# A change to a kernel

A Trainium2 kernel in Tile. Each change is traced through the code before it is run; then its result is given, and at the end why.

## The inputs

From the reference program:

~~~python
kernel_name = 'mk_gnn_preln_d1_gnn_r8_08bc4e'
_drawn_inputs = setup_inputs
def setup_inputs(seed: int=0):
    np.random.seed(seed)
    _w = jnp.asarray
    def _rec_inputs():
        import jax
        import jax.numpy as jnp
        _gk = jax.random.key(seed)
        x = -0.0003713 + 1 * jax.random.normal(jax.random.fold_in(_gk, 1), (12500, 128), jnp.float32)
        _s = jax.random.randint(jax.random.fold_in(_gk, 2), (200000,), 0, 12500, jnp.int32)
        _d = jax.random.randint(jax.random.fold_in(_gk, 3), (200000,), 0, 12500, jnp.int32)
        _loop = jnp.arange(12500, dtype=jnp.int32)
        src = jnp.concatenate([_s, _d, _loop])
        dst = jnp.concatenate([_d, _s, _loop])
        _o = jnp.argsort(dst, stable=True)
        src = src[_o]
        dst = dst[_o]
        edge_attr_48 = -4.21973e-05 + 0.999841 * jax.random.normal(jax.random.fold_in(_gk, 12), (412500, 48), jnp.float32)
        return (x, src, dst, edge_attr_48)
    x, src, dst, edge_attr_48 = _rec_inputs()
    def _L0_gnn_setup():
        import jax, jax.numpy as jnp
        import numpy as np
        N_NODES = 12500
        N_EDGES = 200000
        NODE_DIM = 128
        EDGE_DIM = 48
        GLOBAL_DIM = 64
        N_GRAPHS = 64
        HIDDEN = 256
        key = jax.random.key(seed)
        ks = jax.random.split(key, 9)
        nodes = jax.random.normal(ks[0], (N_NODES, NODE_DIM), dtype=jnp.float32)
        edges = jax.random.normal(ks[1], (N_EDGES, EDGE_DIM), dtype=jnp.float32)
        edge_index = jax.random.randint(ks[2], (2, N_EDGES), 0, N_NODES, dtype=jnp.int64)
        batch = jnp.sort(jax.random.randint(ks[3], (N_NODES,), 0, N_GRAPHS, dtype=jnp.int64))
        graph_globals = jax.random.normal(ks[4], (N_GRAPHS, GLOBAL_DIM), dtype=jnp.float32)
        in_dim = NODE_DIM + EDGE_DIM + GLOBAL_DIM
        s1 = 1.0 / np.sqrt(in_dim)
        s2 = 1.0 / np.sqrt(HIDDEN)
        W1 = jax.random.uniform(ks[5], (in_dim, HIDDEN), minval=-s1, maxval=s1, dtype=jnp.float32)
        b1 = jax.random.uniform(ks[6], (HIDDEN,), minval=-s1, maxval=s1, dtype=jnp.float32)
        W2 = jax.random.uniform(ks[7], (HIDDEN, NODE_DIM), minval=-s2, maxval=s2, dtype=jnp.float32)
        b2 = jax.random.uniform(ks[8], (NODE_DIM,), minval=-s2, maxval=s2, dtype=jnp.float32)
        return {'nodes': nodes, 'edges': edges, 'edge_index': edge_index, 'batch': batch, 'graph_globals': graph_globals, 'W1': W1, 'b1': b1, 'W2': W2, 'b2': b2}
    _L0_gnn_all = _L0_gnn_setup()
    _L0_gnn_in = {k: v for k, v in _L0_gnn_all.items() if k in ('graph_globals', 'W1', 'b1', 'W2', 'b2')}
    del _L0_gnn_all
    return {'x': x, 'src': src, 'dst': dst, 'edge_attr_48': edge_attr_48, 'L0_gnn_graph_globals': _L0_gnn_in['graph_globals'], 'L0_gnn_W1': _L0_gnn_in['W1'], 'L0_gnn_b1': _L0_gnn_in['b1'], 'L0_gnn_W2': _L0_gnn_in['W2'], 'L0_gnn_b2': _L0_gnn_in['b2']}
def setup_inputs(seed=0):
    import zlib
    import numpy as np
    out = dict(_drawn_inputs(seed))
    spreads = {}
    factors = {'L0_gnn_b1': 4.149}
    for name, (base, spread) in spreads.items():
        noise = np.random.default_rng([zlib.crc32(name.encode()), seed]).standard_normal(out[name].shape)
        drawn = base * np.exp(spread * noise) if base else spread * noise
        out[name] = jnp.asarray(drawn.astype(out[name].dtype))
    for name, factor in factors.items():
        out[name] = (out[name] * factor).astype(out[name].dtype)
    return out
~~~

## The kernel

This version passes the check below. Parts that the changes do not touch are left out, as marked.

~~~python
from contextlib import ExitStack
from itertools import groupby
import concourse.bass as bass
import concourse.tile as tile
from concourse import mybir
from concourse.bass import ds
from concourse._compat import with_exitstack
from concourse.masks import make_identity
F32 = mybir.dt.float32
I32 = mybir.dt.int32
AF = mybir.ActivationFunctionType
OP = mybir.AluOpType
AX = mybir.AxisListType
ET = mybir.EngineType
PSUM = bass.MemoryType.PSUM
P = 128
EPS = 1e-5
T = 6
CE = P * T
CG = 4
GE = CG * CE
GI = 11
IE = GI * GE
IN = 1024
BN = 512
R = 4
RZ = 2
DF = 3
GSTEP = 93
BACK = 46
WIN = 186
V = 28
ROW = 320
LEAD = 24
NV = 32
SLOTS = [(1, 6), (2, 7), (3, 8), (4, 9), (5,), (10, 11)]
NS = len(SLOTS)
HI = 64
def pieces(g):
    a = GSTEP * g - BACK if g < GI else IN - BACK
    out = []
    for bank, lo, hi in ((0, 0, BN), (1, BN, 2 * BN), (0, 2 * BN, 3 * BN)):
        s, e = max(a, lo), min(a + WIN, hi)
        if s < e:
            out.append((bank, s - lo, s - a, e - s))
    return out
class Flow:
    def __init__(self, nc, tc):
        self.nc, self.tc = nc, tc
        self.of = {"PE": nc.tensor, "ACT": nc.scalar, "DVE": nc.vector, "POOL": nc.gpsimd, "SP": nc.sync}
        self.seq = []
        self.at = None
    def op(self, eng, name, reads, writes, emit, dma=False, late=None):
        self.seq.append(dict(eng=eng, name=name, r=tuple(reads), w=tuple(writes), emit=emit, dma=dma, it=self.at, late=late or {}))
    def chain(self, eng, name, reads, writes, *fns):
        for n, fn in enumerate(fns):
            self.op(eng, f"{name}.{n}", reads, writes, lambda i, fn=fn: [fn()])
    def order(self, loop):
# ... lines 59 to 62 left out
        self.body, self.ahead = {}, {e: {} for e in self.of}
# ... lines 64 to 71 left out
        before = None
        for o in self.seq:
            e, known = o["eng"], knows[o["eng"]]
            def learn(d):
                for k, v in d["knew"].items():
                    known[k] = max(known.get(k, -1), v)
                known[domain(d)] = max(known.get(domain(d), -1), d["n"])
# ... lines 79 to 113 left out
        waited = {d["name"] for o in self.seq for d in o["waits"]}
        waited |= {n for w in self.body.values() for n, _ in w} | {n for w in self.ahead.values() for n in w}
        made, self.sem, self.rank = {}, {}, {}
        for o in self.seq:
# ... lines 118 to 121 left out
            if key not in made:
                made[key] = [self.tc.alloc_semaphore(key.replace(".", "_")), 0]
# ... lines 124 to 128 left out
        for w in self.body.values():
            for n, back in w:
                self.extra[n] = max(self.extra[n], 1 - (self.at_lo[n] - back))
    def at_name(self, name, it):
        if not hasattr(self, "index"):
            self.index = {}
        if len(self.index) == 0:
            for o in self.seq:
                self.index.setdefault((o["name"], o["it"]), []).append(o)
        return [o for o in self.index.get((name, it), []) if "knew" in o]
    def unit(self, name):
        return 16 if self.first[name]["dma"] else 1
    def prepare(self, eng):
        for n, k in sorted(self.extra.items()):
            if k and self.first[n]["eng"] == eng:
                self.of[eng].sem_inc(self.sem[n], k * self.unit(n))
    def emit(self, o, waits, i):
        eng = self.of[o["eng"]]
# ... lines 147 to 157 left out
    def value(self, d):
        return (self.rank[d["name"], d["count"]] + self.extra[d["name"]]) * self.unit(d["name"])
    def straight(self, some):
        for o in some:
            self.emit(o, [(d["name"], self.sem[d["name"]], self.value(d)) for d in o["waits"]], o["it"])
    def run(self):
        lo, hi = self.loop
# ... lines 165 to 170 left out
        self.straight([o for o in start if o["eng"] != "PE"])
        regs = {}
        for o in body:
            for n, back in self.body.get(o["name"], []):
                u = self.unit(n)
                key = (o["eng"], u, (self.at_lo[n] - lo - back + self.extra[n]) * u)
                if key not in regs:
                    r = self.of[o["eng"]].alloc_register(f"w_{o['eng']}_{len(regs)}")
                    self.of[o["eng"]].reg_mov(r, key[2] + lo * u)
                    regs[key] = r
        def ahead(e):
            for n, c in sorted(self.ahead[e].items()):
                self.of[e].wait_ge(self.sem[n], (self.rank[n, c] + self.extra[n]) * self.unit(n))
        def repeat(o, i):
            waits = []
            for n, back in self.body.get(o["name"], []):
                u = self.unit(n)
                waits.append((n, self.sem[n], regs[(o["eng"], u, (self.at_lo[n] - lo - back + self.extra[n]) * u)]))
            self.emit(o, waits, i)
        def count(e):
            for (f, u, _), r in regs.items():
                if e == f:
                    self.of[e].reg_add(r, r, u)
        others = [e for e in self.of if e != "PE"]
        for e in others:
            ahead(e)
        every = {o["name"] for o in self.seq if o["it"] == hi}
        with nc.Fori(lo, hi + 1, 1, engines=[self.of[e].engine for e in others]) as i:
            for e in others:
                mine = [o for o in body if o["eng"] == e]
                for always, some in groupby(mine, lambda o: o["name"] in every):
                    with ExitStack() as last:
                        if not always:
                            last.enter_context(self.of[e].If(i < hi))
                        for o in some:
                            repeat(o, i)
            for e in others:
                count(e)
        own = [o for o in body if o["eng"] == "PE"]
        cut = [o["name"] for o in own].index(self.mark)
        with nc.Fori(0, hi - lo + 2, 1, engines=[nc.tensor.engine]) as j:
            with nc.tensor.If(j > 0):
                for o in own[cut:]:
                    repeat(o, None)
                count("PE")
            with nc.tensor.If(j < 1):
                self.straight([o for o in start if o["eng"] == "PE"])
                ahead("PE")
            with nc.tensor.If(j < hi - lo + 1):
                for brief, some in groupby(own[:cut], lambda o: o["name"] in self.brief):
                    some = list(some)
                    if not brief:
                        for o in some:
                            repeat(o, None)
                        continue
                    with nc.tensor.If(j > 0):
                        for o in some:
                            repeat(o, None)
                    with nc.tensor.Else():
                        for o in some:
                            repeat(dict(o, emit=self.brief[o["name"]]), None)
        self.straight(end)
def general(tc, x, dst, edge_attr, graph_globals, W1, b1, W2, b2, out):
    nc = tc.nc
    N, D = x.shape
    E, DE = edge_attr.shape
    G = graph_globals.shape[1]
    H = W1.shape[1]
    NCH = -(-E // CE)
    NFULL = E // CE
    TAIL = E - NFULL * CE
    TP = TAIL // T
    NB = -(-NCH // P)
    NH = H // P
    WA = 64
    with tc.tile_pool(name="any", bufs=1) as ap, tc.tile_pool(name="ps_any", bufs=1, space=PSUM) as pp:
        ident = ap.tile([P, P], F32, name="g_ident")
        make_identity(nc, ident)
        iota = ap.tile([P, WA], F32, name="g_iota")
        nc.gpsimd.iota(iota, pattern=[[1, WA]], base=0, channel_multiplier=0, allow_small_or_imprecise_dtypes=True)
        eps = ap.tile([P, 1], F32, name="g_eps")
        nc.vector.memset(eps, EPS)
        aggT = ap.tile([DE, N + WA], F32, name="g_agg")
        nc.vector.memset(aggT, 0.0)
        rel = ap.tile([P, NCH, T], F32, name="g_rel")
        lo_row = ap.tile([1, NB * P], I32, name="g_lo")
        hi_row = ap.tile([1, NB * P], I32, name="g_hi")
        for b in range(NB):
            rows = min(P, NCH - b * P)
            full = min(P, NFULL - b * P)
            di = ap.tile([P, CE], I32, name="g_di")
# ... lines 262 to 269 left out
            df = ap.tile([P, CE], F32, name="g_df")
            nc.vector.tensor_copy(df[:rows], di[:rows])
            sp = ap.tile([P, 2], F32, name="g_sp")
# ... lines 273 to 276 left out
            for s, row in ((0, lo_row), (1, hi_row)):
                pr = pp.tile([1, P], F32, name="g_pr")
# ... lines 279 to 281 left out
            for t in range(T):
                pt = pp.tile([P, P], F32, name="g_pt")
                nc.tensor.transpose(pt[:, :rows], dv[:rows, t, :], ident[:rows, :rows])
                nc.scalar.copy(rel[:, b * P:b * P + rows, t], pt[:, :rows])
        def windows(ev, rv, c):
# ... lines 287 to 289 left out
            r = ap.tile([P, T], F32, name="g_r")
            nc.vector.tensor_scalar(r, rv, float(WA), None, OP.add)
            with tc.For_i(lo, hi + 1, WA) as at:
                at = nc.s_assert_within(at, 0, N - 1, skip_runtime_bounds_check_because="at most hi")
                nc.vector.tensor_scalar(r, r, float(-WA), None, OP.add)
                oh = ap.tile([P, T, WA], F32, name="g_oh")
                nc.vector.tensor_tensor(oh, iota[:, None, :].to_broadcast([P, T, WA]),
                                        r[:, :, None].to_broadcast([P, T, WA]), OP.is_equal)
                ps = pp.tile([DE, WA], F32, name="g_ps")
# ... lines 299 to 301 left out
        with tc.For_i(0, NFULL, 1) as c:
            e = ap.tile([P, T * DE], F32, name="g_e")
            nc.sync.dma_start(e, edge_attr[ds(c * CE, CE)].rearrange("(p t) d -> p (t d)", t=T))
            windows(e, rel[:, ds(c, 1), :].rearrange("p c t -> p (c t)"), ds(c, 1))
        if TAIL:
            e = ap.tile([P, T * DE], F32, name="g_e")
# ... lines 308 to 310 left out
        w1h = ap.tile([D, H], F32, name="g_w1h")
        w1a = ap.tile([DE, H], F32, name="g_w1a")
        w1u = ap.tile([G, H], F32, name="g_w1u")
        w2 = ap.tile([P, NH, D], F32, name="g_w2")
        b1_sb = ap.tile([P, NH], F32, name="g_b1")
        u = ap.tile([G, 1], F32, name="g_u")
        b2_sb = ap.tile([P, D], F32, name="g_b2")
        bias = ap.tile([P, NH], F32, name="g_bias")
# ... lines 319 to 326 left out
        pb = pp.tile([P, NH], F32, name="g_pb")
# ... lines 328 to 330 left out
        def rows_of(v, a, m):
            return (v[a:a + m] if isinstance(a, int) else v[ds(a, m)])
        def mlp(a, m):
            xt = ap.tile([P, D], F32, name="g_x")
            nc.sync.dma_start(xt[:m], rows_of(x, a, m))
            st = ap.tile([P, 6], F32, name="g_st")
            mv = ap.tile([P, 2], F32, name="g_mv")
            nc.vector.bn_stats(st[:m], xt[:m])
            nc.vector.bn_aggr(mv[:m], st[:m])
            sc = ap.tile([P, 1], F32, name="g_sc")
            sh = ap.tile([P, 1], F32, name="g_sh")
# ... lines 342 to 344 left out
            xn = ap.tile([P, D], F32, name="g_xn")
            nc.scalar.activation(xn[:m], xt[:m], AF.Relu, bias=sh[:m], scale=sc[:m])
            pt = pp.tile([P, P], F32, name="g_pt")
            nc.tensor.transpose(pt[:, :m], xn[:m], ident[:m, :m])
            hT = ap.tile([P, P], F32, name="g_hT")
            nc.scalar.copy(hT[:, :m], pt[:, :m])
            ag = ap.tile([DE, P], F32, name="g_ag")
            av = aggT[:, a:a + m] if isinstance(a, int) else aggT[:, ds(a, m)]
            nc.vector.tensor_scalar(ag[:, :m], av, 0.0, None, OP.add)
            hid = ap.tile([P, NH, P], F32, name="g_hid")
            for k in range(NH):
                ph = pp.tile([P, P], F32, name="g_ph")
# ... lines 357 to 359 left out
            po = pp.tile([P, D], F32, name="g_po")
            for k in range(NH):
                nc.tensor.matmul(po[:m], hid[:, k, :m], w2[:, k], start=(k == 0), stop=(k == NH - 1))
            ot = ap.tile([P, D], F32, name="g_ot")
# ... lines 364 to 384 left out
):
    nc = tc.nc
    N, D = x.shape
    E, DE = edge_attr.shape
    G = graph_globals.shape[1]
    H = W1.shape[1]
    NH = H // P
    NIT = E // IE
    NCH = -(-E // CE)
    NFULL = E // CE
    TAIL = E - NFULL * CE
    TP = TAIL // T
    NG = -(-NCH // CG)
    NB = -(-NCH // P)
    RC = NCH - (NIT * GI + 1) * CG
    RN = N - NIT * IN
# ... lines 401 to 403 left out
    flag = ctx.enter_context(tc.tile_pool(name="flag", bufs=1))
    bad = flag.tile([1, 1], I32)
    sbufs = ExitStack()
    const = sbufs.enter_context(tc.tile_pool(name="const", bufs=1))
    psum = sbufs.enter_context(tc.tile_pool(name="psum", bufs=1, space=PSUM))
    def bank(name):
        return psum.tile([P, BN], F32, name=name)
    S = [bank("s0"), bank("s1")]
    agg = [bank("ax"), bank("ay")]
    pt = bank("pt")
    ph = [bank("ph0"), bank("ph1")]
    po = bank("po")
    lead = const.tile([P, LEAD], F32)
    wide = [const.tile([P, len(p) * CG, ROW], F32, name=f"e{s}") for s, p in enumerate(SLOTS)]
    e = [w[:, :, :T * DE] for w in wide]
    rel = const.tile([P, T, ((NIT + 1) * GI + 1) * CG], F32)
    off = const.tile([P, (NIT + 1) * GI + 1], F32)
    worst = const.tile([P, 3], F32)
    far = const.tile([P, 1], F32)
    farm = const.tile([P, 1], F32)
    rel_i = const.tile([P, GI, q], F32)
    off_i = const.tile([P, GI], F32)
    oh = [const.tile([P, len(p) * q, V], F32, name=f"oh{s}") for s, p in enumerate(SLOTS)]
    pl = [const.tile([P, len(p), WIN], F32, name=f"pl{s}") for s, p in enumerate(SLOTS[:-1])]
# ... lines 428 to 430 left out
    pln = const.tile([P, WIN], F32)
    plf = const.tile([P, WIN], F32)
    ssf = const.tile([P, 2, DE], F32)
    ss = [const.tile([P, len(p), DE], F32, name=f"ss{s}") for s, p in enumerate(SLOTS)]
    two = (("a", R), ("b", R), ("r", RZ))
    RR = [r for _, r in two]
    xt = [const.tile([P, r, D], F32, name=f"x{k}") for k, r in two]
    xb = [const.tile([P, r, D], F32, name=f"xb{k}") for k, r in two]
    xn = [const.tile([P, r, D], F32, name=f"xn{k}") for k, r in two]
    hT = [const.tile([P, r, P], F32, name=f"ht{k}") for k, r in two]
    ag = [const.tile([P, r, P], F32, name=f"ag{k}") for k, r in (("s", R), ("r", RZ))]
    hid = [const.tile([P, NH, r, P], F32, name=f"hid{k}") for k, r in two]
    ot = [const.tile([P, r, D], F32, name=f"ot{k}") for k, r in two]
    st = [const.tile([P, r, 6], F32, name=f"st{k}") for k, r in two]
    sm = [const.tile([P, 4, r], F32, name=f"sm{k}") for k, r in two]
    sc = [const.tile([P, r], F32, name=f"sc{k}") for k, r in two]
    sh = [const.tile([P, r], F32, name=f"sh{k}") for k, r in two]
    hold = [const.tile([P, max(NIT - 1, n) * R * D], F32, name=f"hold{k}") for k, n in (("a", -(-(NB + DF) * CE // (R * D))), ("b", 0))]
    ssr = const.tile([P, 2, DE], F32)
    w1h = const.tile([D, H], F32)
    w1a = const.tile([P, H], F32)
    w1u = const.tile([G, H], F32)
    w2 = const.tile([P, NH, D], F32)
    b1_sb = const.tile([P, NH], F32)
    u = const.tile([G, 1], F32)
    b2_sb = const.tile([P, D], F32)
    bias = const.tile([P, NH], F32)
    ident = const.tile([P, P], F32)
    iota_v = const.tile([P, V], F32)
    iota_w = const.tile([P, WIN], F32)
    eps = const.tile([P, 1], F32)
    zero = const.tile([P, 1], F32)
    base = const.tile([P, NIT + 1, GI], F32)
    nmod_i = const.tile([P, 1], I32)
    nmod = const.tile([P, 1], F32)
    m4 = const.tile([P, P // CG], F32)
    a4 = const.tile([P, CG], F32)
    aq = const.tile([P, CG, NV], F32)
    di = [hold[0][:, b * CE:(b + 1) * CE].bitcast(I32) for b in range(NB)]
    df = [hold[0][:, (NB + k) * CE:(NB + k + 1) * CE] for k in range(DF)]
    fc = [const.tile([P, 1], F32, name=f"fc{k}") for k in range(NB)]
    mf = [const.tile([P, P // CG], F32, name=f"mf{k}") for k in range(NB)]
    vv = const.tile([P, NB * P // CG], F32)
    wcol = const.tile([P, 1], F32)
    wmax = const.tile([1, 1], F32)
    f = Flow(nc, tc)
    op = f.op
    A, B, Z = 0, 1, 2
    def dma(eng, name, reads, writes, dst_ap, src_ap):
        def emit(i):
            with nc.allow_non_contiguous_dma(reason="small pieces"):
                return [f.of[eng].dma_start(dst_ap(i) if callable(dst_ap) else dst_ap, src_ap(i) if callable(src_ap) else src_ap)]
        op(eng, name, reads, writes, emit, dma=True)
    def load_dst(b):
        rows = min(P, NCH - b * P)
        full = min(P, NFULL - b * P)
        d = di[b]
        k = f"di{b}"
        dma("SP", f"ld{b}", [], [k], d[:full], dst[b * P * CE:(b * P + full) * CE].rearrange("(c e) -> c e", e=CE))
        if full < rows:
            n = CE // TAIL
            dma("SP", f"ld{b}r", [], [k + "r"], d[full:rows, :n * TAIL].rearrange("a (n e) -> a n e", e=TAIL),
                dst[None, None, E - TAIL:E].to_broadcast([1, n, TAIL]))
            dma("SP", f"ld{b}s", [], [k + "s"], d[full:rows, n * TAIL:], dst[None, E - TAIL:E - TAIL + CE - n * TAIL])
    def span(ap, i, a, n):
        return ap[ds(a(i), n)] if not isinstance(i, int) else ap[a(i):a(i) + n]
    def load_e(s, j, only=None):
        for k, g in enumerate(SLOTS[s]):
            if only not in (None, k):
                continue
            dma("SP", f"le{s}.{k}", [], [f"e{s}.{k}"], e[s][:, k * CG:(k + 1) * CG],
                lambda i, g=g: span(edge_attr, i, lambda i: (i + j) % NIT * IE + g * GE, GE).rearrange("(c p t) d -> p c (t d)", p=P, t=T))
    FULL = NFULL - (NIT * GI + 1) * CG
    def load_rest():
        at = (NIT * GI + 1) * GE
        dma("SP", "lez", [], ["e0.0", "e0.1"], e[0][:, :FULL], edge_attr[at:at + FULL * CE].rearrange("(c p t) d -> p c (t d)", p=P, t=T))
        dma("SP", "lezt", [], ["e0.1", "ezt"], e[0][:TP, FULL], edge_attr[E - TAIL:E].rearrange("(p t) d -> p (t d)", t=T))
    def rows_of(ap, i, a, m, r):
        return span(ap, i, a, m * r).rearrange("(p r) d -> p (r d)", r=r)
    def load_x(k, a, m=P, eng="ACT"):
        r = RR[k]
        dv = xt[k].rearrange("p r d -> p (r d)")
        q = m - m % 16
        dma(eng, f"lx{k}", [], [f"x{k}"], dv[:q], lambda i: rows_of(x, i, a, q, r))
        if q < m:
            dma(eng, f"lx{k}t", [], [f"x{k}t"], dv[q:m], lambda i: rows_of(x, i, lambda i: a(i) + q * r, m - q, r))
    def store(k, a, m=P, eng="SP"):
        r = RR[k]
        dv = ot[k].rearrange("p r d -> p (r d)")
        q = m - m % 16
        dma(eng, f"so{k}", [f"ot{k}"], [], lambda i: rows_of(out, i, a, q, r), dv[:q])
        if q < m:
            dma(eng, f"so{k}t", [f"ot{k}"], [], lambda i: rows_of(out, i, lambda i: a(i) + q * r, m - q, r), dv[q:m])
    flat = base.rearrange("p i g -> p (i g)")
    def dst_shape(b):
        rows = min(P, NCH - b * P)
        return rows, min(P // CG, NG - b * P // CG), b * P // CG
    def dst_1(b):
        rows, n, g0 = dst_shape(b)
        d = di[b]
        k = f"di{b}"
        src = [k] + ([k + "r", k + "s"] if b == NB - 1 else [])
        op("DVE", f"fc{b}", src, [f"fc{b}"], lambda i: [nc.vector.tensor_copy(fc[b][:rows], d[:rows, 0:1])])
        k = b % DF
        op("DVE", f"df{b}", src + [f"fc{b}"], [f"df{k}"], lambda i: [
            nc.vector.tensor_scalar(df[k][:rows], d[:rows], fc[b][:rows], (V - 1) / 2, OP.subtract, OP.subtract)])
        op("DVE", f"mf{b}", [f"fc{b}", "m4"], [f"mf{b}"], lambda i: [nc.vector.tensor_scalar(mf[b][:rows], m4[:rows], fc[b][:rows], None, OP.mult)])
    def dst_2(b):
# ... lines 539 to 544 left out
        for t0 in range(0, T, 3):
# ... lines 546 to 549 left out
            op("ACT", f"cd{b}.{t0}", [key], [f"rel{b}.{t0}"], lambda i, t0=t0, pv=pv: [nc.scalar.copy(rv[:, t0:t0 + 3], pv[:, :, :rows])])
    def dst_3(bk, key, some):
        g0 = some[0] * (P // CG)
        n = min(NG, (some[-1] + 1) * (P // CG)) - g0
        vs = [f"vv{b}" for b in some]
        op("DVE", f"vv{some[0]}", [key, "base"], vs, lambda i: [
            nc.vector.tensor_tensor(vv[:, g0:g0 + n], bk[:, g0:g0 + n], flat[:, g0:g0 + n], OP.subtract)])
        op("DVE", f"of{some[0]}x", vs + ["nmod"], [f"off{b}" for b in some], lambda i: [
            nc.vector.tensor_scalar(off[:, g0:g0 + n], vv[:, g0:g0 + n], nmod, (WIN - V) / 2, OP.add, OP.add)])
    def farthest():
        op("DVE", "fa", ["rel_i"], ["far"], lambda i: [nc.vector.tensor_reduce(
            far, rel_i.rearrange("p g t -> p (g t)"), AX.X, OP.max, apply_absolute_value=True)])
        op("DVE", "fm", ["far"], ["farm"], lambda i: [nc.vector.tensor_tensor(farm, farm, far, OP.max)])
    def verdict_0():
        v0 = NG - 1
        live = NV * (NCH - v0 * CG)
        vs = [f"vv{b}" for b in range(NB)]
        op("DVE", "w0", vs, ["worst1"], lambda i: [nc.vector.tensor_reduce(worst[:, 0:1], vv[:, :v0], AX.X, OP.max, apply_absolute_value=True)])
        op("DVE", "w1", vs, ["worst2"], lambda i: [nc.vector.tensor_reduce(worst[:live, 1:2], vv[:live, v0:NG], AX.X, OP.max, apply_absolute_value=True)])
        f.chain("DVE", "w2", ["worst1", "worst2"], ["worst"],
            lambda: nc.vector.tensor_reduce(worst[:, 2:3], worst[:, 0:2], AX.X, OP.max),
            lambda: nc.vector.tensor_scalar(worst[:, 2:3], worst[:, 2:3], -(WIN - V) / 2, None, OP.add))
    def verdict_1():
        farthest()
        f.chain("DVE", "wc", ["worst", "farm"], ["wcol"],
            lambda: nc.vector.tensor_scalar(wcol, farm, -(V - 1) / 2, None, OP.add),
            lambda: nc.vector.tensor_tensor(wcol, wcol, worst[:, 2:3], OP.max))
    def verdict_2():
        op("PE", "wt", ["wcol", "ident"], ["S1"], lambda i: [nc.tensor.transpose(S[1][:1, 3 * P:], wcol, ident)])
        f.chain("DVE", "wm", ["S1"], ["wmax", "bad"],
            lambda: nc.vector.tensor_reduce(wmax, S[1][:1, 3 * P:], AX.X, OP.max),
            lambda: nc.vector.tensor_scalar(bad, wmax, 0.0, 1.0, OP.max, OP.min))
    def cols(ap, i, a, n):
        return ap[:, ds(a(i), n)] if not isinstance(i, int) else ap[:, a(i):a(i) + n]
    def fetch(j):
        it = (f.at or 0) + j
        g0, g1 = it * GI + 1, min(NG, (it + 1) * GI + 1)
        m = GI * CG
        blocks = [b for b in range(NB) if b * P < g1 * CG and (b + 1) * P > g0 * CG]
        rv = rel_i.rearrange("p g (c t) -> p (g c) t", t=T)
        at = lambda i: ((i + j) * GI + 1) * CG
        op("DVE", "fr", ["relz"] + [f"rel{b}.{t0}" for b in blocks for t0 in (0, 3)], ["rel_i"], lambda i: [nc.vector.tensor_scalar(
            rv, (rel[:, :, at(i):at(i) + m] if isinstance(i, int) else rel[:, :, ds(at(i), m)]).rearrange("p t c -> p c t"),
            0.0, None, OP.add)])
    def fetch_off(j):
        it = (f.at or 0) + j
        g0, g1 = it * GI + 1, min(NG, (it + 1) * GI + 1)
        blocks = [b for b in range(NB) if b * P < g1 * CG and (b + 1) * P > g0 * CG]
        op("DVE", "fo", ["offz"] + [f"off{b}" for b in blocks], ["off_i"], lambda i: [nc.vector.tensor_scalar(
            off_i, cols(off, i, lambda i: (i + j) * GI + 1, GI), 0.0, None, OP.add)])
    def onehot(name, o, reads, r):
        k, n = r.shape[1], r.shape[2]
        ov = o.rearrange("p (k n) v -> p k n v", k=k)
        op("DVE", f"oh{name}", reads + ["iota_v"], [f"oh{name}"], lambda i: [nc.vector.tensor_tensor(
            ov, iota_v[:, None, None, :].to_broadcast([P, k, n, V]), r[:, :, :, None].to_broadcast([P, k, n, V]), OP.is_equal)])
    def windows(name, out, reads, o):
        op("DVE", f"pl{name}", reads + ["iota_w"], [f"pl{name}"], lambda i: [
            nc.vector.tensor_scalar(out[:, j], iota_w, o[j], None, OP.is_equal) for j in range(len(o))])
    def onehots(s):
        g = SLOTS[s]
        onehot(s, oh[s], ["rel_i"], rel_i[:, g[0] - 1:g[0]] if len(g) == 1 else rel_i[:, g[0] - 1:g[1]:g[1] - g[0]])
    def split(name, o, some, reads, value):
        emits, c = [], 0
        for j, frm, w, _, _ in some:
            emits.append((c, j, frm, w))
            c += w
        op("DVE", name, reads + ["iota_w"], [name], lambda i: [
            nc.vector.tensor_scalar(o[:, c:c + w], iota_w[:, frm:frm + w], value(j), None, OP.is_equal) for c, j, frm, w in emits])
    def places_near():
        split("pln", pln, near, ["off_i"], lambda j: off_i[:, SLOTS[-1][j] - 1:SLOTS[-1][j]])
    def places_far():
        split("plf", plf, far_, ["off_i"], lambda j: off_i[:, SLOTS[-1][j] - 1:SLOTS[-1][j]])
    def place_ends(sides):
        todo = []
        for side in sides:
            sv, pv, some = ((ss[5], pln, near), (ssf, plf, far_))[side]
            c = 0
            for j, frm, w, bk, at in some:
                todo.append((-w, side, sv[:, j], pv[:, c:c + w], bk, at, w))
                c += w
        todo.sort(key=lambda v: (v[0], 1 - v[1]))
        fresh = sides == (1,)
        op("PE", "pc5" + "f" * fresh, [v for side in sides for v in (("ss5", "pln"), ("ssf", "plf"))[side]],
           [f"bk{b}" for b in sorted({v[4] for v in todo})], lambda i: [
            nc.tensor.matmul(agg[bk][HI * bk:HI * bk + DE, at:at + w], sv, pv, start=fresh and n == 0, stop=True, skip_group_check=True)
            for n, (_, _, sv, pv, bk, at, w) in enumerate(todo)], late={"ss5": 1} if 0 in sides else None)
    def keep_ends():
        op("ACT", "ssf", ["ss5"], ["ssf"], lambda i: [nc.scalar.copy(ssf, ss[5])])
    def places(s):
        windows(s, pl[s], ["off_i"], [off_i[:, v - 1:v] for v in SLOTS[s]])
    def add_up(name, k, o, ev, sv, reads, n):
        m = -(-n // CG)
        op("PE", f"su{name}", [f"oh{name}"] + reads, [f"S{k}"], lambda i: [
            nc.tensor.matmul(
                S[k][NV * c:NV * c + V, j * DE:(j + 1) * DE], o[:, (j * CG + c) * T + t], ev[:, j * CG + c, t * DE:(t + 1) * DE],
                start=(t == 0), stop=(t == T - 1), skip_group_check=True)
            for j in range(m) for t in range(T) for c in range(min(CG, n - j * CG))], late={f"le{name}.1": CG * T})
        op("ACT", f"ss{name}", [f"S{k}"], [f"ss{name}"], lambda i: [nc.scalar.copy(sv.rearrange("p j d -> p (j d)"), S[k][:, :m * DE])])
    def sums(s):
        m = len(SLOTS[s])
        add_up(s, s % 2, oh[s], e[s], ss[s], [f"e{s}.{j}" for j in range(m)], m * CG)
    def place(s, fresh=(), part=None):
        groups, sv, pv = SLOTS[s], ss[s], pl[s]
        todo = [(n, j) + v for j, g in enumerate(groups) for n, v in enumerate(pieces(g)) if part is None or v[0] == part]
        todo.sort(key=lambda v: v[2] if len(groups) == 1 else (v[0] if v[1] == 0 else 1 - v[0], v[1]))
        seen = set()
        def emit(i):
            seen.clear()
            out = []
            for _, j, bk, at, frm, w in todo:
                h = HI * bk
                out.append(nc.tensor.matmul(agg[bk][h:h + DE, at:at + w], sv[:, j], pv[:, j, frm:frm + w],
                                            start=bk in fresh and bk not in seen, stop=True, skip_group_check=True))
                seen.add(bk)
            return out
        op("PE", f"pc{s}" + ("" if part is None else f".{part}"), [f"ss{s}", f"pl{s}"], [f"bk{b}" for b in sorted({v[2] for v in todo})], emit)
    def stats(k, m=P):
        op("DVE", f"st{k}", [f"x{k}", f"x{k}t"], [f"st{k}"], lambda i: [nc.vector.bn_stats(st[k][:m, r], xt[k][:m, r]) for r in range(RR[k])])
    def variance(k, m=P):
        s = sm[k][:m]
        op("DVE", f"sm{k}.0", [f"st{k}"], [f"sm{k}a"], lambda i: [
            nc.vector.tensor_tensor(s[:, 0:2], st[k][:m, :, 1:3].rearrange("p r c -> p c r"), st[k][:m, :, 4:6].rearrange("p r c -> p c r"), OP.add)])
        op("DVE", f"sm{k}.1", [f"st{k}"], [f"sm{k}b"], lambda i: [
            nc.vector.tensor_tensor(s[:, 2], st[k][:m, :, 1], st[k][:m, :, 4], OP.subtract)])
        f.chain("DVE", f"sm{k}.2", [f"sm{k}a"], [f"sm{k}b"],
            lambda: nc.vector.tensor_tensor(s[:, 2], s[:, 2], s[:, 2], OP.mult),
            lambda: nc.vector.scalar_tensor_tensor(s[:, 3], s[:, 2], D / 4.0, s[:, 1], OP.mult, OP.add))
        op("ACT", f"sq{k}", [f"sm{k}b", "eps"], [f"sc{k}"], lambda i: [nc.scalar.activation(sc[k][:m], s[:, 3], AF.Sqrt, bias=eps[:m], scale=1.0 / D)])
    def shift(k, m=P):
        s = sm[k][:m]
        f.chain("DVE", f"sh{k}", [f"sm{k}a"], [f"sc{k}", f"sh{k}"],
            lambda: nc.vector.reciprocal(sc[k][:m], sc[k][:m]),
            lambda: nc.vector.scalar_tensor_tensor(sh[k][:m], s[:, 0], -0.5, sc[k][:m], OP.mult, OP.mult))
    def norm(k, m=P):
        op("ACT", f"xn{k}", [f"x{k}", f"x{k}t", f"sc{k}", f"sh{k}"], [f"xn{k}"], lambda i: [
            nc.scalar.activation(xn[k][:m, r], xt[k][:m, r], AF.Relu, bias=sh[k][:m, r:r + 1], scale=sc[k][:m, r:r + 1]) for r in range(RR[k])])
    def add_b(k, m=P, eng="DVE"):
        op(eng, f"xb{k}", [f"x{k}", f"x{k}t", "b2"], [f"xb{k}"], lambda i: [
            f.of[eng].tensor_tensor(xb[k][:m], xt[k][:m], b2_sb[:m, None, :].to_broadcast([m, RR[k], D]), OP.add)])
    def turn(k, m=P, bk=None, key="PT", eng="ACT"):
        pv = (pt if bk is None else bk)[:, :RR[k] * P].rearrange("p (r c) -> p r c", r=RR[k])
        copy = nc.scalar.copy if eng == "ACT" else nc.vector.tensor_copy
        op("PE", f"tu{k}", [f"xn{k}", "ident"], [key], lambda i: [nc.tensor.transpose(pv[:, r, :m], xn[k][:m, r], ident[:m, :m]) for r in range(RR[k])])
        op(eng, f"hT{k}", [key], [f"hT{k}"], lambda i: [copy(hT[k][:, :, :m], pv[:, :, :m])])
    def sums_out(k, m=P):
        h, r = HI * (k % 2), RR[k]
        op("ACT", f"ag{k}", [f"bk{k % 2}"], [f"ag{k}"], lambda i: [
            nc.scalar.copy(ag[k // 2][h:h + DE, :, :m], agg[k % 2][h:h + DE, :m * r].rearrange("p (c r) -> p r c", r=r))])
    def layer_x(name, key, o, k, a, first=True, m=P):
        op("PE", f"hh{name}", [f"hT{k}", "w1h"], [key], lambda i: [
            nc.tensor.matmul(o, w1h[:, a * P:(a + 1) * P], hT[k][:, :, :m], start=first, stop=False, skip_group_check=True)])
    def layer_e(name, key, o, k, a, m=P):
        h = HI * (k % 2)
        op("PE", f"ha{name}", [f"ag{k}", "w1a", "w1b"], [key], lambda i: [
            nc.tensor.matmul(o, w1a[h:h + DE, a * P:(a + 1) * P], ag[k // 2][h:h + DE, :, :m], start=False, stop=True, skip_group_check=True)])
    def relu(name, key, o, k, a, m=P, eng="ACT"):
        if eng == "ACT":
            op("ACT", f"hi{name}", [key, "bias"], [f"hid{k}.{a}"], lambda i: [
                nc.scalar.activation(hid[k][:, a, :, :m], o, AF.Relu, bias=bias[:, a:a + 1])])
        else:
            op("DVE", f"hi{name}", [key, "bias"], [f"hid{k}.{a}"], lambda i: [
                nc.vector.tensor_scalar(hid[k][:, a, :, :m], o, bias[:, a:a + 1], 0.0, OP.add, OP.max)])
    middle = [(a, k) + v for a, bs in enumerate(((("PH0", ph[0]), ("PH1", ph[1])), (("PT", pt), ("PO", po)))) for k, v in enumerate(bs)]
    def layers(fn):
        for a, k, key, bk in middle:
            fn(f"{k}.{a}", key, bk.rearrange("p (r c) -> p r c", r=R), k, a)
    def second(k, m=P, bk=None, key="PO", keep=None):
        ov = (po if bk is None else bk)[:, :RR[k] * D].rearrange("p (r d) -> p r d", r=RR[k])
        op("PE", f"w2{k}", [f"hid{k}.{a}" for a in range(NH)] + ["w2"], [key], lambda i: [
            nc.tensor.matmul(ov[:m, r], hid[k][:, a, r, :m], w2[:, a], start=(a == 0), stop=(a == NH - 1)) for r in range(RR[k]) for a in range(NH)])
        if keep is None:
            op("DVE", f"ot{k}", [key, f"xb{k}"], [f"ot{k}"], lambda i: [nc.vector.tensor_tensor(ot[k][:m], ov[:m], xb[k][:m], OP.add)])
        else:
            op("DVE", f"ho{k}", [key, f"xb{k}"] + (["spare"] if k == A else []), [f"hold{k}.{keep(f.at)}"], lambda i: [nc.vector.tensor_tensor(
                cols(hold[k], i, lambda i: keep(i) * (R * D), R * D).rearrange("p (r d) -> p r d", r=R), ov, xb[k], OP.add)])
    def store_held():
        for j in range(NIT - 1):
            for k in (A, B):
                dma("SP", "soh", [f"hold{k}.{j}"], [], rows_of(out, j, lambda j: j * IN + k * BN, P, R), hold[k][:, j * R * D:(j + 1) * R * D])
    def prologue():
        f.at = -1
# ... lines 731 to 733 left out
        for s in range(NS):
            if s == 3:
                load_x(A, lambda i: 0, eng="SP")
                load_x(B, lambda i: BN, eng="SP")
            for k in (0, 1):
                if (s, k) != (5, 1) and k < len(SLOTS[s]):
# ... lines 740 to 747 left out
        pool("io1", ["iota_v"], lambda: nc.gpsimd.iota(iota_v, pattern=[[2, V]], base=1 - V, channel_multiplier=0, allow_small_or_imprecise_dtypes=True))
        pool("io2", ["base"], lambda: nc.gpsimd.iota(base, pattern=[[IN, NIT + 1], [GSTEP, GI]], base=(WIN - V) // 2 - BACK, channel_multiplier=0,
                                                     allow_small_or_imprecise_dtypes=True))
        pool("io3", ["iota_w"], lambda: nc.gpsimd.iota(iota_w, pattern=[[1, WIN]], base=0, channel_multiplier=0, allow_small_or_imprecise_dtypes=True))
        pool("offz", ["offz"], lambda: nc.gpsimd.memset(off[:, NG:], 0.0))
        dma("POOL", "lw1u", [], ["w1u"], w1u, W1[D + DE:D + DE + G])
# ... lines 754 to 757 left out
        dma("POOL", "lw1b", [], ["w1b"], w1a[HI:HI + DE], W1[D:D + DE])
        dma("POOL", "lw2", [], ["w2"], w2, W2.rearrange("(a p) d -> p a d", p=P))
        dma("POOL", "lb2", [], ["b2"], b2_sb, b2[None, :].to_broadcast([P, D]))
        pool("relz", ["relz"], lambda: nc.gpsimd.memset(rel[:, :, NCH:], 0.0))
        op("DVE", "c0", [], ["eps", "zero", "worst1", "worst2"], lambda i: [
            nc.vector.memset(zero, 0.0), nc.vector.memset(eps, EPS), nc.vector.memset(worst, 0.0)])
        op("DVE", "sz", [], ["S0", "S1"], lambda i: [nc.vector.memset(S[k][:, :2 * DE], 0.0) for k in range(2)])
        blank = lambda name, key, dst_ap, shape: op("ACT", name, ["zero"], [key], lambda i: [
            nc.scalar.copy(dst_ap, zero[:shape[0]].to_broadcast(shape) if len(shape) == 2 else zero[:shape[0], :, None].to_broadcast(shape))])
        op("ACT", "c1", ["eps"], ["sc0"], lambda i: [nc.scalar.activation(sc[0][:, 0:1], eps, AF.Sqrt, bias=eps)])
        for k in (A, B):
            blank(f"hidz{k}", f"hid{k}.0", hid[k][:, 0, 0], [P, P])
            blank(f"xbz{k}", f"xb{k}", xb[k], [P, R, D])
        f.chain("DVE", "nm", [], ["nmod_i", "nmod"],
            lambda: nc.vector.tensor_scalar(nmod_i, nmod_i, NV - 1, None, OP.bitwise_and),
            lambda: nc.vector.tensor_copy(nmod, nmod_i))
        op("DVE", "m4", ["ident"], ["m4"], lambda i: [nc.vector.tensor_reduce(m4, ident.rearrange("c (g k) -> c g k", k=CG), AX.X, OP.add)])
        f.chain("DVE", "aq", ["ident"], ["a4", "aq"],
            lambda: nc.vector.tensor_reduce(a4, ident.rearrange("c (g k) -> c k g", k=CG), AX.X, OP.add),
            lambda: nc.vector.tensor_copy(aq, a4[:, :, None].to_broadcast([P, CG, NV])))
        op("DVE", "c3", ["iota_v"], ["iota_v"], lambda i: [nc.vector.tensor_scalar(iota_v, iota_v, 0.5, None, OP.mult)])
        op("DVE", "phz", [], ["PH0", "PH1"], lambda i: [nc.vector.memset(ph[k], 0.0) for k in (A, B)])
        for b in range(NB):
            dst_1(b)
            dst_2(b)
        dst_3(S[0][:, P:], "S0", [0])
        onehot(5, oh[5][:, q:], ["rel0.0", "rel0.3"], rel[:, :, :CG].rearrange("p t c -> p c t"))
        op("PE", "su5", ["oh5", "e5.1"], ["S1"], lambda i: [
            nc.tensor.matmul(S[1][NV * c:NV * c + V, DE:2 * DE], oh[5][:, (CG + c) * T + t], e[5][:, CG + c, t * DE:(t + 1) * DE],
                             start=(t == 0), stop=(t == T - 1), skip_group_check=True)
            for t in range(T) for c in range(CG)])
        load_e(5, 1, 1)
# ... lines 790 to 793 left out
        op("PE", "bi", ["w1u", "u"], ["PH1"], lambda i: [
            nc.tensor.matmul(ph[1][:, NG + a:NG + a + 1], w1u[:, a * P:(a + 1) * P], u, start=True, stop=True, skip_group_check=True) for a in range(NH)])
        op("DVE", "bj", ["PH1", "b1"], ["bias"], lambda i: [nc.vector.tensor_tensor(bias, ph[1][:, NG:NG + NH], b1_sb, OP.add)])
        dst_3(ph[1], "PH1", range(1, NB))
        onehots(2)
        fetch_off(1)
        op("DVE", "spare", [], ["spare"] + [f"di{b}" for b in range(NB)] + [f"di{NB - 1}r", f"di{NB - 1}s"] + [f"df{k}" for k in range(DF)],
           lambda i: [nc.vector.memset(hold[0][:, 0:1], 0.0)])
        for s in (3, 4, 5):
            onehots(s)
        for s in (0, 1, 2, 3, 4):
            places(s)
        places_near()
        split("plf", plf, far_, ["off0"], lambda j: off[:, 0:1])
        op("DVE", "f0", ["rel0.0", "rel0.3"], ["farm"], lambda i: [nc.vector.tensor_reduce(farm, rel[:, :, :CG], AX.XY, OP.max, apply_absolute_value=True)])
    def body(it):
        f.at = it
        def add_slots(*some):
            for s in some:
                sums(s)
                if it < NIT - 1:
                    load_e(s, 1)
        keep = lambda i: (i + NIT - 2) % (NIT - 1)
        farthest()
        fetch(1)
        add_slots(0, 1)
        for k in (A, B):
            stats(k)
            variance(k)
        add_slots(2)
        onehots(0)
        shift(A)
        shift(B)
        onehots(1)
        onehots(2)
        norm(A)
        norm(B)
        for k in (A, B):
            second(k, P, ph[k], f"PH{k}", keep)
            add_b(k)
        add_slots(3, 4, 5)
        if it < NIT - 1:
            load_x(A, lambda i: (i + 1) % NIT * IN)
            load_x(B, lambda i: (i + 1) % NIT * IN + BN)
        for s in (3, 4, 5):
            onehots(s)
        turn(A)
        turn(B, P, po, "PO")
        place(0, (0, 1))
        for s in (1, 2, 3, 4):
            place(s)
        place_ends((0, 1))
        sums_out(A)
        sums_out(B)
        keep_ends()
        places_far()
        fetch_off(1)
        for s in (0, 1, 2, 3, 4):
            places(s)
        places_near()
        layers(layer_x)
        layers(layer_e)
        layers(relu)
    def epilogue():
        f.at = NIT
        m = RN // RZ
        load_rest()
        store_held()
        add_b(Z, m, "POOL")
        stats(Z, m)
        variance(Z, m)
        shift(Z, m)
        norm(Z, m)
        rest = lambda j, c: P if j * CG + c < FULL else TP
        op("PE", "sur", ["oh0", "oh1", "e0.0", "e0.1", "ezt"], ["S0"], lambda i: [
            nc.tensor.matmul(S[0][NV * c:NV * c + V, j * DE:(j + 1) * DE], oh[j][:rest(j, c), c * T + t], e[0][:rest(j, c), j * CG + c, t * DE:(t + 1) * DE],
                             start=(t == 0), stop=(t == T - 1), skip_group_check=True)
            for j, t, c in [(0, t, c) for t in range(T) for c in range(CG)] + [(1, t, c) for c in range(RC - CG) for t in range(T)]])
        op("ACT", "ssr", ["S0"], ["ssr"], lambda i: [nc.scalar.copy(ssr.rearrange("p j d -> p (j d)"), S[0][:, :2 * DE])])
# ... lines 873 to 884 left out
        for a in range(NH):
            layer_x(f"z{a}", "S0", zr[a], Z, a, a == 0, m)
        for a in range(NH):
            layer_e(f"z{a}", "S0", zr[a], Z, a, m)
        for a in range(NH):
            relu(f"z{a}", "S0", zr[a], Z, a, m)
        verdict_2()
        second(B, P, ph[B], "PH1")
        store(B, lambda i: (i - 1) * IN + BN, eng="ACT")
        second(Z, m, pt, "PT")
        store(Z, lambda i: i * IN, m)
        for e_ in f.of:
            op(e_, f"rb{e_}", ["bad"], [], lambda i, e_=e_: [f.of[e_].reg_load(flag_of[f.of[e_].engine], bad[0:1, 0:1])])
    flags = nc.alloc_registers("bad")
    flag_of = {r.engine: r for r in flags}
    prologue()
    for it in range(NIT):
        body(it)
    epilogue()
    f.at = NIT + 1
    ends = [f"ot{k}" for k in range(3)] + [f"x{k}" for k in (A, B)] + [f"hold{k}.{j}" for k in (A, B) for j in range(NIT - 1)]
    op("SP", "end", [], ends, lambda i: [nc.sync.nop(nofuse=True)])
    f.order((0, NIT - 1))
    f.mark = "su3"
    f.brief = {f"w2{k}": lambda i, k=k: [nc.tensor.matmul(ph[k][:, 0:1], hid[k][:, 0, 0], w2[:, 0, 0:1], start=True, stop=True)] for k in (A, B)}
    tc.mark_branch_hint_location("skip", engines=[ET.PE, ET.DVE])
    with tc.tile_critical(no_gpsimd_drain=True):
        f.run()
    isbad = nc.snap(flags, min_val=0, max_val=1)
    sbufs.close()
    with tc.If(isbad >= 1, label="skip"):
        general(tc, x, dst, edge_attr, graph_globals, W1, b1, W2, b2, out)
_INS = ["x", "dst", "edge_attr_48", "L0_gnn_graph_globals", "L0_gnn_W1", "L0_gnn_b1", "L0_gnn_W2", "L0_gnn_b2"]
_OUTS = [((12500, 128), "float32")]
def kernel(**inputs):
    import numpy as _np
    import concourse.bacc as _bacc
    import concourse.tile as _tile
    from concourse import mybir as _mybir
    from concourse.bass_utils import run_bass_kernel_spmd as _run
    nc = _bacc.Bacc("TRN2", target_bir_lowering=False, num_devices=1)
    arrays, args = {}, []
    for name in _INS:
        a = _np.ascontiguousarray(inputs[name])
        arrays[f"in_{name}_dram"] = a
        args.append(nc.dram_tensor(f"in_{name}_dram", a.shape, _mybir.dt.from_np(a.dtype), kind="ExternalInput").ap())
    for i, (shape, dtype) in enumerate(_OUTS):
        dt = _mybir.dt.from_np(_np.dtype(dtype))
        args.append(nc.dram_tensor(f"out_{i}_dram", shape, dt, kind="ExternalOutput").ap())
# ... lines 934 to 939 left out
~~~

## The check

Each version is built for the chip and then run in the instruction-level simulator with its race detector on. The run must end, and the outputs must be finite and agree with the reference within bounds. A version can fail by a data race, a semaphore race, a deadlock, NaN or inf, wrong values, a read of memory that it has not written, or a refusal by the build. The simulator fills memory that was never written with NaN and refuses most reads of bytes that still belong to an earlier tile. Tile gives a tile its slot at its first write; tiles of one tag take their slots in the order in which the code first writes them, while other ready work may be reordered; a deadlock over slots is found when the kernel is built.

## Change 1, to the kernel above

~~~diff
--- before.py
+++ after.py
@@ -213,9 +213,11 @@
                 for o in own[cut:]:
                     repeat(o, None)
                 count("PE")
-            with nc.tensor.If(j < 1):
-                self.straight([o for o in start if o["eng"] == "PE"])
-                ahead("PE")
+            with nc.tensor.Else():
+                with nc.Fori(0, 2, 1, engines=[nc.tensor.engine]) as k:
+                    with nc.tensor.If(k > 0):
+                        self.straight([o for o in start if o["eng"] == "PE"])
+                        ahead("PE")
             with nc.tensor.If(j < hi - lo + 1):
                 for brief, some in groupby(own[:cut], lambda o: o["name"] in self.brief):
                     some = list(some)
@@ -709,14 +711,18 @@
         else:
             op("DVE", f"hi{name}", [key, "bias"], [f"hid{k}.{a}"], lambda i: [
                 nc.vector.tensor_scalar(hid[k][:, a, :, :m], o, bias[:, a:a + 1], 0.0, OP.add, OP.max)])
-    middle = [(a, k) + v for a, bs in enumerate(((("PH0", ph[0]), ("PH1", ph[1])), (("PT", pt), ("PO", po)))) for k, v in enumerate(bs)]
+    middle = [(a, k) + v for a, bs in ((1, (("PT", pt), ("PO", po))), (0, (("PH0", ph[0]), ("PH1", ph[1])))) for k, v in enumerate(bs)]
     def layers(fn):
         for a, k, key, bk in middle:
             fn(f"{k}.{a}", key, bk.rearrange("p (r c) -> p r c", r=R), k, a)
-    def second(k, m=P, bk=None, key="PO", keep=None):
+    def second_begun(k, bk, key, n):
+        ov = bk.rearrange("p (r d) -> p r d", r=R)
+        op("PE", f"w2{k}a", [f"hid{k}.{a}" for a in range(NH)] + ["w2"], [key], lambda i: [
+            nc.tensor.matmul(ov[:, r], hid[k][:, a, r], w2[:, a], start=(a == 0), stop=(a == NH - 1)) for r in range(n) for a in range(NH)])
+    def second(k, m=P, bk=None, key="PO", keep=None, begun=0):
         ov = (po if bk is None else bk)[:, :RR[k] * D].rearrange("p (r d) -> p r d", r=RR[k])
         op("PE", f"w2{k}", [f"hid{k}.{a}" for a in range(NH)] + ["w2"], [key], lambda i: [
-            nc.tensor.matmul(ov[:m, r], hid[k][:, a, r, :m], w2[:, a], start=(a == 0), stop=(a == NH - 1)) for r in range(RR[k]) for a in range(NH)])
+            nc.tensor.matmul(ov[:m, r], hid[k][:, a, r, :m], w2[:, a], start=(a == 0), stop=(a == NH - 1)) for r in range(begun, RR[k]) for a in range(NH)])
         if keep is None:
             op("DVE", f"ot{k}", [key, f"xb{k}"], [f"ot{k}"], lambda i: [nc.vector.tensor_tensor(ot[k][:m], ov[:m], xb[k][:m], OP.add)])
         else:
@@ -767,6 +773,8 @@
         op("ACT", "c1", ["eps"], ["sc0"], lambda i: [nc.scalar.activation(sc[0][:, 0:1], eps, AF.Sqrt, bias=eps)])
         for k in (A, B):
             blank(f"hidz{k}", f"hid{k}.0", hid[k][:, 0, 0], [P, P])
+            if k == B:
+                blank("hidl", "hid1.1", hid[k][:, :, R - 1], [P, NH, P])
             blank(f"xbz{k}", f"xb{k}", xb[k], [P, R, D])
         f.chain("DVE", "nm", [], ["nmod_i", "nmod"],
             lambda: nc.vector.tensor_scalar(nmod_i, nmod_i, NV - 1, None, OP.bitwise_and),
@@ -814,38 +822,43 @@
                 if it < NIT - 1:
                     load_e(s, 1)
         keep = lambda i: (i + NIT - 2) % (NIT - 1)
+        add_slots(0, 1)
+        stats(A)
+        variance(A)
         farthest()
         fetch(1)
-        add_slots(0, 1)
-        for k in (A, B):
-            stats(k)
-            variance(k)
-        add_slots(2)
         onehots(0)
+        add_slots(2, 3)
+        stats(B)
+        variance(B)
         shift(A)
+        onehots(1)
         shift(B)
-        onehots(1)
         onehots(2)
+        add_slots(4, 5)
+        onehots(3)
         norm(A)
         norm(B)
-        for k in (A, B):
-            second(k, P, ph[k], f"PH{k}", keep)
-            add_b(k)
-        add_slots(3, 4, 5)
-        if it < NIT - 1:
-            load_x(A, lambda i: (i + 1) % NIT * IN)
-            load_x(B, lambda i: (i + 1) % NIT * IN + BN)
-        for s in (3, 4, 5):
-            onehots(s)
-        turn(A)
-        turn(B, P, po, "PO")
         place(0, (0, 1))
         for s in (1, 2, 3, 4):
             place(s)
         place_ends((0, 1))
+        second(A, P, ph[A], "PH0", keep)
+        add_b(A)
+        for s in (4, 5):
+            onehots(s)
+        second_begun(B, ph[B], "PH1", R - 1)
         sums_out(A)
         sums_out(B)
+        if it < NIT - 1:
+            load_x(A, lambda i: (i + 1) % NIT * IN)
+        turn(A)
+        turn(B, P, po, "PO")
+        second(B, P, ph[B], "PH1", keep, R - 1)
+        add_b(B)
         keep_ends()
+        if it < NIT - 1:
+            load_x(B, lambda i: (i + 1) % NIT * IN + BN)
         places_far()
         fetch_off(1)
         for s in (0, 1, 2, 3, 4):
@@ -905,8 +918,8 @@
     ends = [f"ot{k}" for k in range(3)] + [f"x{k}" for k in (A, B)] + [f"hold{k}.{j}" for k in (A, B) for j in range(NIT - 1)]
     op("SP", "end", [], ends, lambda i: [nc.sync.nop(nofuse=True)])
     f.order((0, NIT - 1))
-    f.mark = "su3"
-    f.brief = {f"w2{k}": lambda i, k=k: [nc.tensor.matmul(ph[k][:, 0:1], hid[k][:, 0, 0], w2[:, 0, 0:1], start=True, stop=True)] for k in (A, B)}
+    f.mark = "tu0"
+    f.brief = {n: lambda i, k=k: [nc.tensor.matmul(ph[k][:, 0:1], hid[k][:, 0, 0], w2[:, 0, 0:1], start=True, stop=True)] for n, k in (("w20", A), ("w21a", B))}
     tc.mark_branch_hint_location("skip", engines=[ET.PE, ET.DVE])
     with tc.tile_critical(no_gpsimd_drain=True):
         f.run()
~~~

### Trace

1. The diff, in order.
 - `run`: the PE `If(j < 1)` block becomes the `Else` of `If(j > 0)`, and holds a two-trip PE loop that runs the start code when `k > 0`.
 - `middle`: layer half a=1 (PT, PO) now comes before a=0 (PH0, PH1).
 - `second_begun`: new PE op `w2{k}a` into rows 0..n-1 of a bank. `second` gains `begun`, which skips those rows.
 - Prologue: new ACT op `hidl` zeroes `hid[1][:, :, 3]` under key `hid1.1`.
 - `body`: new order. Sums come first, one-hots are interleaved, places precede `w20` and `w21a`, then come turns, `w21`, and the layers. The two x loads are separated.
 - `f.mark` goes from `su3` to `tu0`. `f.brief` is now for `w20` and `w21a`.

2. Sizes. CE = 768 and IE = 11·4·768 = 33792, so NIT = 412500 // 33792 = 12, lo = 0 and hi = 11. The PE loop has j = 0..12. NCH = 538, NB = 5, R = 4, NH = 2.

3. Does the start code still run exactly once?
 - At j=0 `If(j > 0)` is false and the `Else` follows it directly. Inner trip k=0 skips; k=1 runs `self.straight(...)` and `ahead("PE")`.
 - At j=1..12 the `Else` is not entered.
 - Semaphore increments in the start code therefore happen once, with immediate wait values, before `own[:cut]` of j=0, as before. `count("PE")` stays in the j>0 branch, after `own[cut:]`.
 - The inner loop lists only the PE engine, so no other engine must meet it. Its variable `k` is not otherwise used in `run`. This closes.

4. PE order against recorded order.
 - The PE body list is now su0..su5, pc0..pc4, pc5, w20, w21a, tu0, tu1, w21, hh0.1, hh1.1, hh0.0, hh1.0, then the four ha.
 - The cut at `tu0` puts su0..w21a in `own[:cut]` and tu0..ha in `own[cut:]`.
 - j=0: start, then the head of iteration 0. j=1: tail of 0, count, head of 1. j=6: tail of 5, count, head of 6. j=12: tail of 11 and count, with no head, by `If(j < hi - lo + 1)`.
 - The order equals recorded order, so every wait points to something earlier in one linear sequence. The wait registers rise after the tail, once per iteration. No cycle arises from the moved lines. How `order` derives the waits is partly left out.

5. The brief group. In `own[:cut]`, w20 and w21a are adjacent, so `groupby` gives one brief group at the end. At j=0 each emits a single matmul from `hid[k][:, 0, 0]`, which `hidz{k}` zeroed, into `ph[k][:, 0:1]`. The recorded entry is copied by `dict(o, emit=...)`, keeping its name and waits. Later trips emit the full lists.

6. Does `w21` at iteration 0 read unwritten bytes? It lies in the tail, so it has no brief form.
 - At j=1 it runs r=3, a=0 and 1, reading `hid[1][:, 0, 3]` and `hid[1][:, 1, 3]`. The blank's destination `hid[k][:, :, R - 1]` is [128, 2, 128], exactly those two.
 - The source is `zero[:128, :, None]` broadcast from [128,1,1] to that shape, legal for a ScalarE copy in SBUF.
 - The key is `hid1.1`, which `w21` reads, so the a=0 bytes written under the other half's key are ordered too.
 - Later `hi1.0` overwrites them, but it waits for `w21` as a reader of `hid1.0`, and `w21` follows `hidl`. Ordered.

7. What does `ho1` of iteration 0 read? All of `ph[1]`: column 0 from the brief matmul, 384..511 from `w21`, the rest from `phz`'s zeros or the prologue's finite values. It goes with the zeroed `xb[1]` to keep(0) = 10. Iteration 1 writes slot 0, iteration 6 slot 5, iteration 11 slot 21 mod 11 = 10, overwriting the dummy before `store_held`. Finite and discarded.

8. Splitting a bank's accumulation.
 - `w21a` runs r=0,1,2, each with a=0 start and a=1 stop; `w21` then runs r=3 the same way.
 - The start clears written-bits of the whole bank, and the Trainium skill's page on PSUM says bits are cleared, not data. Rows 0..2 are already complete, so they keep their values.
 - tu0 and tu1 in between write PT and PO only. No VectorE or ScalarE access to PH1 lies between; `ho1` is recorded after `w21`, reads PH1, and so orders on it.
 - `hid1.*` is rewritten only by relus recorded after `w21`. Closed.

9. Layer order. A `middle` tuple is (a, k, key, bank), so a=1 still pairs with PT and PO and a=0 with PH0 and PH1, and weights and bias index by a. `hh0.1` into PT must follow `hT0`'s read of PT; key PT covers that. `hh0.0` into PH0 follows `ho0`, `hh1.0` into PH1 follows `ho1`, both recorded earlier. Each hh starts its whole bank and each ha adds to it, with no other start in that bank between. Closed.

10. One-hots against sums. `oh[s]` must be used by `sums(s)` before the next contents. New order: sums 0,1; farthest; fetch(1); onehots 0; sums 2,3; onehots 1,2; sums 4,5; onehots 3; later 4,5. Each sum precedes its one-hot, and every one-hot follows `fetch(1)`. `farthest` still precedes `fetch(1)`, so iteration 11's offsets are judged in it and the last fetch in `verdict_1`. The `load_e` of each slot still follows its sum.

11. Places. `place(0, (0, 1))` is first into both agg banks and starts them; keys bk0 and bk1 order it behind the previous `sums_out`. `ss{s}` is ready after the sums. `place_ends` reads the old `ssf` before `keep_ends`, and `plf`, `pln`, `pl` are rewritten later. Its `late` wait skips only the first matmul, which the sort (unchanged) places; relative PE order pc0..pc5 is unchanged.

12. x tiles. `load_x(A)` comes after `norm(A)` and `add_b(A)`, `load_x(B)` after `norm(B)` and `add_b(B)`; stats are earlier. `add_b` follows the hold that reads the old `xb`. In iteration 11 neither load is recorded, and each lies in its own `If(i < hi)` run on ACT. Shift follows variance for each k, norm follows both. Closed.

13. Epilogue. `second(B, P, ph[B], "PH1")` has begun=0 and computes all four rows under `w21`. Part of that region is left out.

14. Resources: no new tile. A few semaphores and a loop register are added; the semaphore mapping is partly left out, so their total cannot be formed.

15. Forecast: no fault stands. The riskiest new access is `w21` reading `hid[1][:, :, 3]` in iteration 0 before any relu; `blank("hidl", "hid1.1", hid[k][:, :, R - 1], [P, NH, P])` closes it. Remaining doubt lies in the nested PE loop and the unseen parts of `order`. The version should pass.

Verdict before the run: it passes the check (chance of passing: 88 in 100).

### Result

The version passed the check.

## Why change 1 passed

A near version read memory that it had not written, or went out of bounds:

~~~text
RuntimeError: Attempt to read data for sbuf tensor hidb_122 (id: 55) accessed memory that's uninitialized
~~~

From that version to this one:

~~~diff
--- before.py
+++ after.py
@@ -774,4 +774,6 @@
         for k in (A, B):
             blank(f"hidz{k}", f"hid{k}.0", hid[k][:, 0, 0], [P, P])
+            if k == B:
+                blank("hidl", "hid1.1", hid[k][:, :, R - 1], [P, NH, P])
             blank(f"xbz{k}", f"xb{k}", xb[k], [P, R, D])
         f.chain("DVE", "nm", [], ["nmod_i", "nmod"],
~~~

The easiest place to break is the first run of `w21`. With `f.mark = "tu0"`, `w21` falls in `own[cut:]`, where `f.brief` has no effect; the brief form covers only `w20` and `w21a`. At j=1 the tail of iteration 0 therefore issues `second(B, P, ph[B], "PH1", keep, R - 1)` in full. It reads `hid[1][:, 0, 3]` and `hid[1][:, 1, 3]` before any relu has written `hid[1]`, because `layers(relu)` is recorded after it.

`blank("hidl", "hid1.1", hid[k][:, :, R - 1], [P, NH, P])` writes exactly those two 128-column blocks. `w21` lists `hid1.1` among its reads, so it is ordered behind the write. The `hidz{k}` blank alone is not enough: it zeroes only `hid[k][:, 0, 0]`.

The near version differs only in lacking that blank. Its message names `hidb_122` as uninitialized, and `hid` for k="b" is `hid[1]`. The message does not name the reader, but by the printed code only `w21` reads the two row-3 blocks before the relus write `hid[1]`: `w21a` takes rows 0 to 2, and its brief form reads only `hid[1][:, 0, 0]`. The rule that memory must be written before it is read comes from the check and the message.

The product is a dummy: keep(0) = 10, and iteration 11 writes slot 21 mod 11 = 10 again before `store_held`. The `start` of row 3 clears written-bits, not the data of rows 0 to 2, as the Trainium skill's PSUM page states.

The trace in hindsight. The forecast was right. Step 6 decided it: it asked what `w21` reads in iteration 0 and closed on the blank that the near version lacks. Step 7 adds that the dummy result is discarded. Steps 4 and 11 rested partly on left-out lines: the derivation of waits in `order`, and how `emit` applies `late`. Step 14 gave no count of the added semaphores and left their total open. The pass settles for the simulator the doubts about unseen wait derivation and the nested PE loop; no run on a chip is shown.

To carry over. When an operation is split or the loop cut is moved in a software-pipelined loop, list which pieces run in the first trip without their short form, and check that every byte they read was written under a key they wait on.
